# A change to a kernel

A Trainium2 kernel in raw Bass. Each change is traced through the code before it is run; then its result is given, and at the end why.

## The inputs

From the reference program:

~~~python
kernel_name = 'mk_gnn_ffn_d2_gnn_r8_9b8a14'
~~~

The reference program's inputs, by name, type and shape:

~~~text
x: float32 [1250, 512]
src: int32 [40000]
dst: int32 [40000]
L0_gnn_Ws_self: float32 [3, 512, 512]
L0_gnn_Ws_neigh: float32 [3, 512, 512]
L0_gnn_bs: float32 [3, 512]
L0_ffn_gate_w: float32 [16, 512]
L0_ffn_expert_bias: float32 [16]
L0_ffn_shared_gate_up: float32 [1024, 512]
L0_ffn_shared_down: float32 [512, 512]
L0_ffn_expert_gate_up: float32 [16, 1024, 512]
L0_ffn_expert_down: float32 [16, 512, 512]
L1_gnn_norm1_g: float32 [512]
L1_gnn_norm1_b: float32 [512]
L1_gnn_norm2_g: float32 [512]
L1_gnn_norm2_b: float32 [512]
L1_gnn_W_conv: float32 [512, 512]
L1_gnn_b_conv: float32 [512]
L1_gnn_Wq: float32 [512, 512]
L1_gnn_Wk: float32 [512, 512]
L1_gnn_Wv: float32 [512, 512]
L1_gnn_Wo: float32 [512, 512]
L1_gnn_proj: float32 [256, 64]
L1_ffn_input_patterns: float32 [256, 512]
L1_ffn_process_input_weights: float32 [1024, 256]
L1_ffn_process_values: float32 [1024, 256]
L1_ffn_output_input_weights: float32 [256, 256]
L1_ffn_output_patterns: float32 [256, 512]
~~~

## The kernel

This version passes the check below. Parts that the changes do not touch are left out, as marked.

~~~python
from contextlib import ExitStack
import concourse.bass as bass
import concourse.mybir as mybir
F32 = mybir.dt.float32
BF16 = mybir.dt.bfloat16
FP16 = mybir.dt.float16
I32 = mybir.dt.int32
U32 = mybir.dt.uint32
ALU = mybir.AluOpType
ACT = mybir.ActivationFunctionType
AX = mybir.AxisListType
N_TOK, D = 1250, 512
TP = 125
NT = N_TOK // TP
KD = D // 128
TOK_CHUNKS = [(0, 418), (418, 416), (834, 416)]
N_EDGES = 40000
ECH = N_EDGES // TP
EPAIR = ECH // 2
N_GNN = 3
LN_EPS, BN_EPS = 1e-5, 1e-5
N_EXP, TOP_K, D_FF = 16, 3, 512
SLOTS = 128
MIN_BLOCKS = -(-N_TOK * TOP_K // SLOTS)
MAX_BLOCKS = (N_TOK * TOP_K + N_EXP * SLOTS) // SLOTS
HEADS, DH, M_FEAT, N_DENSE = 8, 64, 256, 256
K_EPS = 1e-6
N_IN, N_PROC, D_PV, N_OUT, K_PROC = 256, 1024, 256, 256, 128
REPLACED = -3.0e38
class Lane:
    def __init__(self, sem):
        self.sem, self.steps, self.count, self.seen = sem, [], 0, {}
    def wait(self, *tokens):
        for t in tokens:
            if t is None:
                continue
            if isinstance(t, list):
                self.wait(*t)
                continue
            sem, value = t
            if self.seen.get(id(sem), 0) < value:
                self.seen[id(sem)] = value
                self.steps.append(lambda e, sem=sem, value=value: e.wait_ge(sem, value))
    def do(self, fn, *tokens):
        self.wait(*tokens)
        self.count += 1
        self.steps.append(lambda e: fn(e).then_inc(self.sem, 1))
        return (self.sem, self.count)
    def raw(self, fn, *tokens):
        self.wait(*tokens)
        self.steps.append(fn)
    def run(self, eng):
        for s in self.steps:
            s(eng)
class Landing:
    def __init__(self, sem):
        self.sem, self.total = sem, 0
    def dma(self, lane, out, in_, *tokens):
        lane.wait(*tokens)
        self.total += 16
        lane.steps.append(lambda e: e.dma_start(out, in_).then_inc(self.sem, 16))
        return (self.sem, self.total)
def build(nc, a, upto=9):
    ctx = ExitStack()
    with ctx:
        def sb(name, shape, dt=F32):
            return ctx.enter_context(nc.sbuf_tensor("sb_" + name, shape, dt))[:]
        def sem(name):
            return ctx.enter_context(nc.semaphore(name))
        PE, DVE, SC, POOL = (Lane(sem("done_" + n)) for n in ("pe", "dve", "act", "pool"))
        SP = Lane(sem("done_sp"))
        def landing(name):
            return Landing(sem("ld_" + name))
        x_res = sb("x_res", [TP, NT, D])
        a_reg = sb("a_reg", [128, NT * N_TOK])
        adj = a_reg[0:TP, :].rearrange("p (t n) -> p t n", n=N_TOK)
        htok = sb("htok", [TP, NT, D])
        hT = sb("hT", [128, KD, N_TOK])
        z_reg = sb("z_reg", [128, NT * D])
        z = z_reg[0:TP, :].rearrange("p (t n) -> p t n", n=D)
        w_reg = sb("w_reg", [128, 2, 6 * 1024])
        w_conv = sb("w_conv", [128, KD, D])
        blk = sb("blk", [128, 3584])
        ident = sb("ident", [128, 128])
        inv_deg = sb("inv_deg", [TP, NT])
# ... lines 86 to 92 left out
        tmp = blk[0:TP, 1536:2560].rearrange("p (l d) -> p l d", d=D)
        psum = ctx.enter_context(nc.psum_tensor("psum", [128, 8, 512], F32))
        bank_free = [None] * 8
        turn = [0]
        def bank(lo=0, hi=8):
            b = lo + turn[0] % (hi - lo)
            turn[0] += 1
            return b
        def group(out, pairs):
            def fn(e):
                for n, (l, r) in enumerate(pairs):
                    ins = e.matmul(out, l, r, start=(n == 0), stop=(n == len(pairs) - 1))
                return ins
            return fn
        def pipeline(n, *stages):
            for t in range(n + len(stages) - 1):
                for s in reversed(range(len(stages))):
                    if 0 <= t - s < n:
                        stages[s](t - s)
# ... lines 112 to 126 left out
        a_row = z_reg[0:TP, o:o + N_TOK]
        o += N_TOK
        assert o <= NT * D
        ld_edges = landing("edges")
        ld_edges.dma(SC, src_i, a["src"])
        edges_in = ld_edges.dma(SC, dst_i, a["dst"])
        ld_w0 = landing("w0")
# ... lines 134 to 137 left out
        wc_in = ld_wc.dma(SP, w_conv.rearrange("p k n -> p (k n)"), a["L1_gnn_W_conv"])
# ... lines 139 to 142 left out
        t_id = POOL.do(lambda e: e.affine_select(out=ident, in_=ident, compare_op=ALU.not_equal, fill=1.0,
                                                 base=0, pattern=[[-1, 128]], channel_multiplier=1), t_id0)
# ... lines 145 to 147 left out
                                 allow_small_or_imprecise_dtypes=True))
        t_iota = POOL.do(lambda e: e.iota(ramps[:, 1, :], [[-1, EPAIR]], base=EPAIR, channel_multiplier=0,
                                          allow_small_or_imprecise_dtypes=True))
        t_c0 = DVE.do(lambda e: e.memset(sel, 0.0))
        sel_flat = sel.rearrange("p a b -> p (a b)")
        DVE.do(lambda e: e.memset(sel_flat[:, 0:NT * NT:NT + 1], 1.0), t_c0)
        DVE.do(lambda e: e.memset(sel_flat[:, NT:NT * NT:NT + 1], -1.0))
        DVE.do(lambda e: e.memset(zeros, 0.0))
        DVE.do(lambda e: e.memset(ones_row, 1.0))
        t_const = DVE.do(lambda e: e.memset(eps, LN_EPS))
# ... lines 158 to 169 left out
        bank_free[6] = t
# ... lines 171 to 179 left out
        t_span = DVE.do(lambda e: e.tensor_scalar(span_i[:, 1:2], span[:, 0, 0:1], 1.0, None, ALU.max), t)
        def layer_norm(dst, src, ready):
            for i in range(NT):
                t = DVE.do(lambda e, i=i: e.bn_stats(stats[:, i, :], src[:, i, :]), ready[i])
            for i in range(NT):
                t2 = DVE.do(lambda e, i=i: e.bn_aggr(mv[:, i, :], stats[:, i, :]), t)
            t = SC.do(lambda e: e.activation(rstd, mv[:, :, 1], ACT.Sqrt, bias=eps[0:TP, :]), t2, t_const)
            t = DVE.do(lambda e: e.reciprocal(rstd, rstd), t)
            return [DVE.do(lambda e, i=i: e.tensor_scalar(dst[:, i, :], src[:, i, :], mv[:, i, 0:1],
                                                          rstd[:, i:i + 1], ALU.subtract, ALU.mult), t)
                    for i in range(NT)]
        def to_features(src, ready, free=None, relu=False, banks=(0, 8), engines=None):
            out = []
            for i in range(NT):
                out.append(turn_tile(src, i, ready[i], free, relu, banks))
            return out
        def turn_tile(src, i, ready, free, relu, banks=(0, 8), eng=None):
            b = bank(*banks)
            def fn(e):
                for k in range(KD):
                    ins = e.transpose(psum[:, b, k * TP:(k + 1) * TP], src[:, i, k * 128:(k + 1) * 128],
                                      ident[0:TP, 0:TP])
                return ins
            t = PE.do(fn, ready, bank_free[b], t_id)
            view = psum[:, b, 0:KD * TP].rearrange("p (k n) -> p k n", k=KD)
            dst = hT[:, :, i * TP:(i + 1) * TP]
            if relu:
                t = SC.do(lambda e: e.activation(dst, view, ACT.Relu), t, free)
            else:
                t = SC.do(lambda e: e.copy(dst, view), t, free)
            bank_free[b] = t
            return t
# ... lines 212 to 247 left out
            return ins
        ln_ready = layer_norm(htok, x_res, [[x_in, t_cnt]] * NT)
        dve_state, pe_state = {}, {}
        row_free = [None]
        adj_done = []
        def bucket_sum(b):
            pb = 3 * (b % 2)
            DVE.raw(lambda e: build_bucket_dve(e, b, dve_state), t_span, t_iota)
            t = PE.do(lambda e: build_bucket_pe(e, b, pe_state, pb), t_span, t_const,
                      [bank_free[pb + n] for n in range(3)])
            SC.wait(row_free[0])
            for n, (o, w) in enumerate(TOK_CHUNKS):
                t2 = SC.do(lambda e, n=n, o=o, w=w: e.activation(a_row[:, o:o + w], psum[0:TP, pb + n, 0:w], ACT.Copy,
                                                                accum_out=deg3[:, b, n:n + 1]), t)
            for n in range(3):
                bank_free[pb + n] = t2
            rows[b] = t2
        rows = {}
        def bucket_turn(b):
            for g, s0 in enumerate(range(0, NT, 4)):
                ns = min(4, NT - s0)
                q = 6 + turn[0] % 2
                turn[0] += 1
                def fn(e, s0=s0, ns=ns, q=q):
                    for s in range(ns):
                        ins = e.transpose(psum[0:TP, q, s * TP:(s + 1) * TP],
                                          a_row[:, (s0 + s) * TP:(s0 + s + 1) * TP], ident[0:TP, 0:TP])
                    return ins
                t = PE.do(fn, rows[b], bank_free[q], t_id)
                row_free[0] = t
                bank_free[q] = SC.do(lambda e, s0=s0, ns=ns, q=q: e.copy(
                    adj[:, s0:s0 + ns, b * TP:(b + 1) * TP],
                    psum[0:TP, q, 0:ns * TP].rearrange("p (s n) -> p s n", n=TP)), t)
            adj_done.append(bank_free[q])
        turned = to_features(htok, ln_ready)
        pipeline(NT, bucket_sum, bucket_turn)
        t = DVE.do(lambda e: e.tensor_reduce(inv_deg, deg3, AX.X, ALU.add), adj_done[-1])
        t = DVE.do(lambda e: e.tensor_scalar(inv_deg, inv_deg, 1.0, None, ALU.max), t)
        t_inv = DVE.do(lambda e: e.reciprocal(inv_deg, inv_deg), t)
        def z_tiles(w, ready, free):
            out = []
            for i in range(NT):
                b = bank()
                t = PE.do(group(psum[0:TP, b, :], [(hT[:, k, i * TP:(i + 1) * TP], w[:, k, :]) for k in range(KD)]),
                          ready[i], bank_free[b])
                cp = SC.do if i % 2 else DVE.do
                f = (lambda e, i=i, b=b: e.copy(z[:, i, :], psum[0:TP, b, :])) if i % 2 else \
                    (lambda e, i=i, b=b: e.tensor_copy(z[:, i, :], psum[0:TP, b, :]))
                bank_free[b] = cp(f, t, free)
                out.append(bank_free[b])
            return out
        def neigh_pairs(i):
            return [(adj[:, s, i * TP:(i + 1) * TP], z[:, s, :]) for s in range(NT)]
        h_ready, z_free, self_free = turned, adj_done[-1], [None, None]
        PE.wait(w0_in)
        for l in range(N_GNN):
            w_self, w_neigh = w_gnn[:, 2 * l], w_gnn[:, 2 * l + 1]
            z_ready = z_tiles(w_neigh, h_ready, z_free)
            last = l == N_GNN - 1
            new = {}
            def sums(i):
                bs, bn = bank(), bank()
                t_s = PE.do(group(psum[0:TP, bs, :], [(hT[:, k, i * TP:(i + 1) * TP], w_self[:, k, :])
                                                      for k in range(KD)] + [(ones_row, bias_rows[:, l, :])]),
                            bank_free[bs])
                t_n = PE.do(group(psum[0:TP, bn, :], neigh_pairs(i)), z_ready, bank_free[bn])
                t = SC.do(lambda e: e.copy(tmp[:, i % 2, :], psum[0:TP, bs, :]), t_s, self_free[i % 2])
                bank_free[bs] = t
                t = DVE.do(lambda e: e.scalar_tensor_tensor(htok[:, i, :], psum[0:TP, bn, :], inv_deg[:, i:i + 1],
                                                            tmp[:, i % 2, :], ALU.mult, ALU.add), t, t_n, t_inv)
                bank_free[bn] = self_free[i % 2] = t
                if last:
                    t = DVE.do(lambda e: e.tensor_tensor(x_res[:, i, :], x_res[:, i, :], htok[:, i, :], ALU.add), t)
                new[i] = t
            def turns(i):
                new[i] = turn_tile(htok, i, new[i], None, True)
            if last:
                pipeline(NT, sums)
            else:
# ... lines 327 to 329 left out
        x_ready = h_ready
        t_l0 = (PE.sem, PE.count)
        if upto >= 2:
# ... lines 333 to 346 left out
            rows_dram = nc.dram_tensor("rows", [N_TOK, D], F32).ap()
            list_dram = nc.dram_tensor("slot_tokens", [MAX_BLOCKS * SLOTS, 1], I32).ap()
            outs_dram = nc.dram_tensor("slot_outs", [MAX_BLOCKS * SLOTS, D], F32).ap()
# ... lines 350 to 364 left out
            def small(n, w=N_EXP * NT):
                return rt[:, n * w:(n + 1) * w]
            def by_tile(v):
                return v.rearrange("p (t n) -> p t n", t=NT)
# ... lines 369 to 380 left out
            before = sb("before", [TP, TP], BF16)
# ... lines 382 to 505 left out
            HF = D_FF // 2
# ... lines 507 to 624 left out
            RING = NT
# ... lines 626 to 639 left out
        if upto >= 3:
# ... lines 641 to 678 left out
                    def fn(e, w=w, f2=f2, b=b):
                        for f in range(2):
                            for k in range(KD):
                                c = (f2 * 2 + f) * 128
                                ins = e.matmul(psum[:, b, f * 256:(f + 1) * 256], w[:, k, c:c + 128], hT[:, k, 0:N_DENSE],
                                               start=(k == 0), stop=(k == KD - 1))
                        return ins
# ... lines 686 to 721 left out
                def fn(e):
                    for s in range(2):
                        ins = e.matmul(psum[:, b, s * 256:(s + 1) * 256], qk[n][rows, h // 2, s * 128:(s + 1) * 128],
                                       projT[rows, :], start=True, stop=True)
                    return ins
# ... lines 727 to 788 left out
                def fn_t(e):
                    for m in range(2):
                        for s in range(2):
                            ins = e.transpose(psum[:, bt, m * 256 + s * 128:m * 256 + (s + 1) * 128],
                                              qf[:, r, s, m * 128:(m + 1) * 128], ident)
                    return ins
# ... lines 795 to 814 left out
            for s in range(2):
                b = bank()
                def fn(e, s=s, b=b):
                    for k in range(KD):
                        ins = e.transpose(psum[:, b, k * 128:(k + 1) * 128], attn[:, s, k * 128:(k + 1) * 128], ident)
                    return ins
# ... lines 821 to 825 left out
            for i in range(4):
                b = bank()
                t = PE.do(group(psum[0:TP, b, :], [(attnT[:, k, i * TP:(i + 1) * TP], w_o[:, k, :]) for k in range(KD)]),
                          t_at, wb_in, bank_free[b])
                t_ha = bank_free[b] = SC.do(lambda e, i=i, b=b: e.copy(h_attn[:, i, :], psum[0:TP, b, :]), t,
                                            head[HEADS - 1]["out"])
            bst = s3[:, 0:72].rearrange("p (k c s) -> p k c s", k=KD, c=3)
            bmv = s3[:, 72:80].rearrange("p (k s) -> p k s", k=KD)
# ... lines 834 to 845 left out
            for k in range(KD):
                t_xn = DVE.do(lambda e, k=k: e.tensor_scalar(hT[:, k, :], hT[:, k, :], bsc[:, k:k + 1],
                                                             bsh[:, k:k + 1], ALU.mult, ALU.add), t, t_qkv)
            z_ready = z_tiles(w_conv, [[t_xn, wc_in]] * NT, head[HEADS - 1]["out"])
            ctmp = z_t = w_reg[0:TP, 0, 4096:5120].rearrange("p (r d) -> p r d", r=2)
            y_ready, ct_free = [], [None, None]
            for i in range(NT):
                b = bank()
                t = PE.do(group(psum[0:TP, b, :], neigh_pairs(i)), z_ready, bank_free[b])
                t = bank_free[b] = DVE.do(lambda e, i=i, b=b: e.scalar_tensor_tensor(
                    ctmp[:, i % 2, :], psum[0:TP, b, :], inv_deg[:, i:i + 1], rows3[:, 0, :], ALU.mult, ALU.add), t,
                    t_ha, norms_in)
# ... lines 858 to 861 left out
            adj_over = (PE.sem, PE.count)
            def token_mean(src, ready):
                b = bank()
                t = None
                for i in range(NT):
                    t = PE.do(lambda e, i=i: e.matmul(psum[0:TP, b, :], mean_w, src(i), start=(i == 0),
                                                      stop=(i == NT - 1)), ready[i], bank_free[b])
                return b, t
            bm, t_mean = token_mean(lambda i: htok[:, i, :], y_ready)
            c_ready, s_ready = [], []
            for i in range(NT):
                c_ready.append(DVE.do(lambda e, i=i: e.tensor_tensor(htok[:, i, :], htok[:, i, :], psum[0:TP, bm, :],
                                                                     ALU.subtract), t_mean))
                s_ready.append(SC.do(lambda e, i=i: e.square(z[:, i, :], htok[:, i, :]), c_ready[i], adj_over))
            bank_free[bm] = c_ready[-1]
            bv, t_var = token_mean(lambda i: z[:, i, :], s_ready)
            sc2 = ctmp[:, 0, :]
            t = bank_free[bv] = SC.do(lambda e: e.activation(sc2, psum[0:TP, bv, :], ACT.Sqrt, bias=eps[0:TP, :]),
                                      t_var, y_ready)
# ... lines 881 to 889 left out
        if upto >= 4:
            ld_d = landing("values")
            w_pv = w_conv.rearrange("p k n -> p (k n)").rearrange("p (k n) -> p k n", n=D_PV)
            t_zc = (PE.sem, PE.count)
            ld_d.dma(SP, w_conv.rearrange("p k n -> p (k n)"), a["w_values"], t_zc)
            w_oi_flat = a_reg[:, 10720:11232]
            w_oi_r = w_oi_flat.rearrange("p (k n) -> p k n", k=2)
            d_in = ld_d.dma(SP, w_oi_flat, a["w_oi"], adj_over)
            w_pi = w_reg[:, 1, 2048:4096].rearrange("p (k n) -> p k n", k=2)
            w_ip = w_reg[:, 1, 4096:5120].rearrange("p (k n) -> p k n", k=KD)
            w_op = w_reg[:, 1, 5120:6144].rearrange("p (k n) -> p k n", k=2)
            actsT = z_reg[:, 0:2 * N_TOK].rearrange("p (k n) -> p k n", k=2)
            ring3 = a_reg[0:TP, 0:3072].rearrange("p (r n) -> p r n", r=3)
            work = a_reg[0:TP, 3072:5120].rearrange("p (r n) -> p r n", r=2)
            wexp = a_reg[0:TP, 5120:7168].rearrange("p (r n) -> p r n", r=2)
            wT = a_reg[:, 7168:9168].rearrange("p (r k n) -> p r k n", r=2, k=8)
            agg = a_reg[0:TP, 9168:9680].rearrange("p (r n) -> p r n", r=2)
            aggT = a_reg[:, 9680:10180].rearrange("p (r k n) -> p r k n", r=2, k=2)
            outT = a_reg[:, 10180:10680].rearrange("p (r k n) -> p r k n", r=2, k=2)
            best = a_reg[0:TP, 10680:10712].rearrange("p (r n) -> p r n", r=4)
            negm = a_reg[0:TP, 10712:10716]
            wsum = a_reg[0:TP, 10716:10720]
            ln_ready = layer_norm(htok, x_res, x_ready)
            turned = to_features(htok, ln_ready)
            t_ia = []
# ... lines 915 to 920 left out
                        actsT[:, f, o:o + w], psum[:, b, 0:w], ACT.Gelu), t, t_var)
                    t_ia.append(bank_free[b])
            it = [{} for _ in range(NT)]
            def process(i):
                me, r = it[i], i % 3
                for half_ in range(2):
                    b = bank()
                    t = PE.do(group(psum[0:TP, b, :], [(actsT[:, k, i * TP:(i + 1) * TP],
                                                        w_pi[:, k, half_ * 512:(half_ + 1) * 512]) for k in range(2)]),
                              t_ia, bank_free[b])
                    bank_free[b] = me["acts"] = SC.do(lambda e, b=b, half_=half_: e.activation(
                        ring3[:, r, half_ * 512:(half_ + 1) * 512], psum[0:TP, b, :], ACT.Gelu), t, adj_over,
                        it[i - 3]["weights"] if i >= 3 else None)
            def choose(i):
                me, r, q = it[i], i % 3, i % 2
                acts, rest = ring3[:, r, :], work[:, q, :]
                src, t = acts, me["acts"]
                for n in range(K_PROC // 8):
                    top = best[:, 2 * q + n % 2, :]
                    t = DVE.do(lambda e, top=top, src=src: e.max(top, src), t)
                    if n == 0:
                        t_neg = DVE.do(lambda e, top=top: e.tensor_scalar(negm[:, q:q + 1], top[:, 0:1], -1.0, None,
                                                                         ALU.mult), t)
                        t_exp = SC.do(lambda e: e.activation(wexp[:, q, :], acts, ACT.Exp, bias=negm[:, q:q + 1]), t_neg,
                                      it[i - 2]["turned"] if i >= 2 else None)
                    t = DVE.do(lambda e, top=top, src=src: e.match_replace(rest, top, src, REPLACED), t)
                    src = rest
                me["weights"] = DVE.do(lambda e: e.scalar_tensor_tensor(
                    wexp[:, q, :], rest, REPLACED, wexp[:, q, :], ALU.is_equal, ALU.mult, accum_out=wsum[:, q:q + 1]),
                    t, t_exp)
                me["sum"] = DVE.do(lambda e: e.reciprocal(wsum[:, 2 + q:3 + q], wsum[:, q:q + 1]), me["weights"],
                                   it[i - 2]["agg"] if i >= 2 else None)
            def values(i):
                me, q = it[i], i % 2
                for g in range(2):
                    b = bank()
                    def fn(e, g=g, b=b):
                        for k in range(4):
                            c = (4 * g + k) * 128
                            ins = e.transpose(psum[:, b, k * TP:(k + 1) * TP], wexp[:, q, c:c + 128], ident[0:TP, 0:TP])
                        return ins
                    me["turned"] = t = PE.do(fn, me["weights"], bank_free[b])
                    t_w = bank_free[b] = SC.do(lambda e, g=g, b=b: e.copy(
                        wT[:, q, 4 * g:4 * g + 4, :], psum[:, b, 0:4 * TP].rearrange("p (k n) -> p k n", k=4)), t,
                        it[i - 2]["aggp"] if i >= 2 else None)
                b = bank()
                me["aggp"] = PE.do(group(psum[0:TP, b, 0:D_PV], [(wT[:, q, k, :], w_pv[:, k, :]) for k in range(8)]),
                                   t_w, d_in, bank_free[b])
                me["agg"] = bank_free[b] = SC.do(lambda e, b=b: e.activation(
                    agg[:, q, :], psum[0:TP, b, 0:D_PV], ACT.Copy, scale=wsum[:, 2 + q:3 + q]), me["aggp"], me["sum"])
                b = bank()
                def fn_t(e, b=b):
                    for k in range(2):
                        ins = e.transpose(psum[:, b, k * TP:(k + 1) * TP], agg[:, q, k * 128:(k + 1) * 128],
                                          ident[0:TP, 0:TP])
                    return ins
                t = PE.do(fn_t, me["agg"], bank_free[b])
                t = bank_free[b] = SC.do(lambda e, b=b: e.copy(
                    aggT[:, q], psum[:, b, 0:2 * TP].rearrange("p (k n) -> p k n", k=2)), t)
                b = bank()
                def fn_o(e, b=b):
                    for f in range(2):
                        for k in range(2):
                            ins = e.matmul(psum[:, b, f * TP:(f + 1) * TP], w_oi_r[:, k, f * 128:(f + 1) * 128],
                                           aggT[:, q, k, :], start=(k == 0), stop=(k == 1))
                    return ins
                t = PE.do(fn_o, t, bank_free[b])
                t = bank_free[b] = SC.do(lambda e, b=b: e.activation(
                    outT[:, q], psum[:, b, 0:2 * TP].rearrange("p (k n) -> p k n", k=2), ACT.Gelu), t)
                b = me["bank"] = bank()
                me["out"] = PE.do(group(psum[0:TP, b, :], [(outT[:, q, k, :], w_op[:, k, :]) for k in range(2)]), t,
                                  bank_free[b])
                bank_free[b] = me["out"]
            ld_out = landing("out")
            o_dram = a["out"].rearrange("(t p) d -> t p d", p=TP)
            def finish(i):
                b = it[i]["bank"]
                t = bank_free[b] = DVE.do(lambda e: e.tensor_tensor(x_res[:, i, :], x_res[:, i, :], psum[0:TP, b, :],
                                                                    ALU.add), it[i]["out"])
                ld_out.dma(SP, o_dram[i], x_res[:, i, :], t)
            pipeline(NT, process, choose, values, finish)
            SP.wait((ld_out.sem, ld_out.total))
        else:
            ld_out = landing("out")
            o_dram = a["out"].rearrange("(t p) d -> p t d", p=TP)
            SP.wait(x_ready)
            ld_out.dma(SP, o_dram[0:112], x_res[0:112])
            SP.wait(ld_out.dma(SP, o_dram[112:TP], x_res[112:TP]))
        block = ctx.enter_context(nc.Block())
        block.sync(SP.run)
# ... lines 1011 to 1045 left out
def kernel(**inputs):
# ... lines 1047 to 1051 left out
    aps = {n: nc.dram_tensor(n, list(v.shape), mybir.dt.from_np(v.dtype), kind="ExternalInput").ap()
           for n, v in arrays.items()}
    aps["out"] = nc.dram_tensor("out", [N_TOK, D], F32, kind="ExternalOutput").ap()
# ... lines 1055 to 1058 left out
~~~

## The check

Each version is built for the chip and then run in the instruction-level simulator with its race detector on. The run must end, and the outputs must be finite and agree with the reference within bounds. A version can fail by a data race, a semaphore race, a deadlock, NaN or inf, wrong values, a read of memory that it has not written, or a refusal by the build. The simulator fills memory that was never written with NaN and refuses most reads of bytes that still belong to an earlier tile.

## Change 1, to the kernel above

~~~diff
--- before.py
+++ after.py
@@ -26,6 +26,8 @@
 HEADS, DH, M_FEAT, N_DENSE = 8, 64, 256, 256
 K_EPS = 1e-6
 N_IN, N_PROC, D_PV, N_OUT, K_PROC = 256, 1024, 256, 256, 128
+FORCE_GENERAL = None
+BIG = 0
 REPLACED = -3.0e38
 class Lane:
     def __init__(self, sem):
@@ -49,6 +51,11 @@
     def raw(self, fn, *tokens):
         self.wait(*tokens)
         self.steps.append(fn)
+    def split(self, fn, *tokens):
+        self.wait(*tokens)
+        self.count += 1
+        self.steps.append(fn)
+        return (self.sem, self.count)
     def run(self, eng):
         for s in self.steps:
             s(eng)
@@ -72,12 +79,16 @@
         def landing(name):
             return Landing(sem("ld_" + name))
         x_res = sb("x_res", [TP, NT, D])
-        a_reg = sb("a_reg", [128, NT * N_TOK])
-        adj = a_reg[0:TP, :].rearrange("p (t n) -> p t n", n=N_TOK)
+        PITCH = TP + TP % 2
+        a_reg = sb("a_reg", [128, NT * NT * PITCH])
+        half_a = NT * NT * PITCH // 2
+        adj = [part.bitcast(BF16).rearrange("p (s t n) -> p s t n", s=NT, t=NT)
+               for part in (a_reg[0:TP, 0:half_a], a_reg[0:TP, half_a:])]
         htok = sb("htok", [TP, NT, D])
         hT = sb("hT", [128, KD, N_TOK])
         z_reg = sb("z_reg", [128, NT * D])
-        z = z_reg[0:TP, :].rearrange("p (t n) -> p t n", n=D)
+        z_part = [part.rearrange("p (t n) -> p t n", n=D)
+                  for part in (z_reg[0:TP, 0:NT * D // 2].bitcast(BF16), z_reg[0:TP, NT * D // 2:].bitcast(BF16))]
         w_reg = sb("w_reg", [128, 2, 6 * 1024])
         w_conv = sb("w_conv", [128, KD, D])
         blk = sb("blk", [128, 3584])
@@ -127,6 +138,13 @@
         a_row = z_reg[0:TP, o:o + N_TOK]
         o += N_TOK
         assert o <= NT * D
+        spare = htok.rearrange("p t n -> p (t n)")
+        w_row = NT * PITCH // 2
+        *parts4, lo_junk = (
+            spare[:, j * w_row:(j + 1) * w_row].bitcast(BF16).rearrange("p (t n) -> p t n", n=PITCH)[:, :, 0:TP]
+            for j in range(5))
+        a_parts = [parts4[0:2], parts4[2:4]]
+        a_row_t = a_row.rearrange("p (t n) -> p t n", n=TP)
         ld_edges = landing("edges")
         ld_edges.dma(SC, src_i, a["src"])
         edges_in = ld_edges.dma(SC, dst_i, a["dst"])
@@ -148,6 +166,12 @@
                                  allow_small_or_imprecise_dtypes=True))
         t_iota = POOL.do(lambda e: e.iota(ramps[:, 1, :], [[-1, EPAIR]], base=EPAIR, channel_multiplier=0,
                                           allow_small_or_imprecise_dtypes=True))
+        ident_b = sb("ident_b", [TP, TP], BF16)
+        lo_sum = sb("lo_sum", [TP, NT])
+        lo_flag = sb("lo_flag", [1, 1], I32)
+        ones_tp = sb("ones_tp", [TP, 1])
+        DVE.do(lambda e: e.tensor_copy(ident_b, ident[0:TP, 0:TP]), t_id)
+        DVE.do(lambda e: e.memset(ones_tp, 1.0))
         t_c0 = DVE.do(lambda e: e.memset(sel, 0.0))
         sel_flat = sel.rearrange("p a b -> p (a b)")
         DVE.do(lambda e: e.memset(sel_flat[:, 0:NT * NT:NT + 1], 1.0), t_c0)
@@ -193,11 +217,12 @@
             for i in range(NT):
                 out.append(turn_tile(src, i, ready[i], free, relu, banks))
             return out
-        def turn_tile(src, i, ready, free, relu, banks=(0, 8), eng=None):
+        def turn_tile(src, i, ready, free, relu, banks=(0, 8), row=None):
             b = bank(*banks)
+            row = i if row is None else row
             def fn(e):
                 for k in range(KD):
-                    ins = e.transpose(psum[:, b, k * TP:(k + 1) * TP], src[:, i, k * 128:(k + 1) * 128],
+                    ins = e.transpose(psum[:, b, k * TP:(k + 1) * TP], src[:, row, k * 128:(k + 1) * 128],
                                       ident[0:TP, 0:TP])
                 return ins
             t = PE.do(fn, ready, bank_free[b], t_id)
@@ -248,7 +273,7 @@
             return ins
         ln_ready = layer_norm(htok, x_res, [[x_in, t_cnt]] * NT)
         dve_state, pe_state = {}, {}
-        row_free = [None]
+        row_free, parts_free = [None], [None, None]
         adj_done = []
         def bucket_sum(b):
             pb = 3 * (b % 2)
@@ -261,48 +286,73 @@
                                                                 accum_out=deg3[:, b, n:n + 1]), t)
             for n in range(3):
                 bank_free[pb + n] = t2
-            rows[b] = t2
+            t_hi = SC.do(lambda e: e.copy(a_parts[b % 2][0], a_row_t), t2, parts_free[b % 2], turned)
+            row_free[0] = rows[b] = POOL.do(lambda e: e.tensor_tensor(a_parts[b % 2][1], a_row_t, a_parts[b % 2][0], ALU.subtract), t_hi)
+            rows[b] = [t_hi, rows[b]]
+            SC.do(lambda e: e.activation(lo_junk, a_parts[b % 2][1], ACT.Square, accum_out=lo_sum[:, b:b + 1]), rows[b])
         rows = {}
         def bucket_turn(b):
-            for g, s0 in enumerate(range(0, NT, 4)):
-                ns = min(4, NT - s0)
-                q = 6 + turn[0] % 2
-                turn[0] += 1
-                def fn(e, s0=s0, ns=ns, q=q):
-                    for s in range(ns):
-                        ins = e.transpose(psum[0:TP, q, s * TP:(s + 1) * TP],
-                                          a_row[:, (s0 + s) * TP:(s0 + s + 1) * TP], ident[0:TP, 0:TP])
-                    return ins
-                t = PE.do(fn, rows[b], bank_free[q], t_id)
-                row_free[0] = t
-                bank_free[q] = SC.do(lambda e, s0=s0, ns=ns, q=q: e.copy(
-                    adj[:, s0:s0 + ns, b * TP:(b + 1) * TP],
-                    psum[0:TP, q, 0:ns * TP].rearrange("p (s n) -> p s n", n=TP)), t)
+            for part in range(2):
+                for s0 in range(0, NT, 8):
+                    ns = min(8, NT - s0)
+                    q = 6 + turn[0] % 2
+                    turn[0] += 1
+                    out = psum[0:TP, q, :].bitcast(BF16)
+                    def fn(e, part=part, s0=s0, ns=ns, out=out):
+                        for s in range(ns):
+                            ins = e.transpose(out[:, s * PITCH:s * PITCH + TP], a_parts[b % 2][part][:, s0 + s, :], ident_b)
+                        return ins
+                    t = PE.do(fn, rows[b], bank_free[q], t_const)
+                    bank_free[q] = SC.do(lambda e, part=part, s0=s0, ns=ns, out=out: e.copy(
+                        adj[part][:, s0:s0 + ns, b, 0:TP],
+                        out[:, 0:ns * PITCH].rearrange("p (s n) -> p s n", n=PITCH)[:, :, 0:TP]), t)
+            parts_free[b % 2] = t
             adj_done.append(bank_free[q])
         turned = to_features(htok, ln_ready)
-        pipeline(NT, bucket_sum, bucket_turn)
+        pipeline(NT, bucket_sum, lambda b: None, bucket_turn)
         t = DVE.do(lambda e: e.tensor_reduce(inv_deg, deg3, AX.X, ALU.add), adj_done[-1])
         t = DVE.do(lambda e: e.tensor_scalar(inv_deg, inv_deg, 1.0, None, ALU.max), t)
         t_inv = DVE.do(lambda e: e.reciprocal(inv_deg, inv_deg), t)
-        def z_tiles(w, ready, free):
-            out = []
+        t = DVE.do(lambda e: e.tensor_reduce(lo_sum[:, 0:1], lo_sum, AX.X, ALU.add), adj_done[-1])
+        t = PE.do(lambda e: e.matmul(psum[0:1, 6, 0:1], lo_sum[:, 0:1], ones_tp, start=True, stop=True), t,
+                  bank_free[6])
+        t_flag = bank_free[6] = DVE.do(lambda e: e.tensor_scalar(lo_flag, psum[0:1, 6, 0:1], 1.0, None, ALU.min), t)
+        big = {}
+        def load_flag(e):
+            big["flag"] = e.value_load(lo_flag[0:1, 0:1], min_val=0, max_val=1)
+        PE.raw(load_flag, t_flag)
+        def z_tiles(w, ready, free, third, diff):
+            out, diff_free = [], [None, None]
+            parts = z_part + [third]
             for i in range(NT):
                 b = bank()
                 t = PE.do(group(psum[0:TP, b, :], [(hT[:, k, i * TP:(i + 1) * TP], w[:, k, :]) for k in range(KD)]),
                           ready[i], bank_free[b])
-                cp = SC.do if i % 2 else DVE.do
-                f = (lambda e, i=i, b=b: e.copy(z[:, i, :], psum[0:TP, b, :])) if i % 2 else \
-                    (lambda e, i=i, b=b: e.tensor_copy(z[:, i, :], psum[0:TP, b, :]))
-                bank_free[b] = cp(f, t, free)
-                out.append(bank_free[b])
-            return out
-        def neigh_pairs(i):
-            return [(adj[:, s, i * TP:(i + 1) * TP], z[:, s, :]) for s in range(NT)]
+                d = diff[:, i % 2, :]
+                t = SC.do(lambda e, i=i, b=b: e.copy(parts[0][:, i, :], psum[0:TP, b, :]), t, free)
+                t = bank_free[b] = DVE.do(lambda e, i=i, b=b, d=d: e.tensor_tensor(
+                    d, psum[0:TP, b, :], parts[0][:, i, :], ALU.subtract), t, diff_free[i % 2])
+                t = DVE.do(lambda e, i=i, d=d: e.tensor_copy(parts[1][:, i, :], d), t)
+                t = diff_free[i % 2] = POOL.do(lambda e, i=i, d=d: e.tensor_tensor(
+                    parts[2][:, i, :], d, parts[1][:, i, :], ALU.subtract), t)
+                out.append(t)
+            return out, parts
+        def neighbours(out, parts, i, *tokens):
+            def pairs(adj_parts):
+                return [(a_part[:, s, i, 0:TP], z_[:, s, :])
+                        for a_part in adj_parts for s in range(NT) for z_ in parts]
+            def fn(e):
+                with e.If(big["flag"] > BIG):
+                    group(out, pairs(adj))(e).then_inc(PE.sem, 1)
+                with e.Else():
+                    group(out, pairs(adj[:1]))(e).then_inc(PE.sem, 1)
+            return PE.split(fn, *tokens)
         h_ready, z_free, self_free = turned, adj_done[-1], [None, None]
         PE.wait(w0_in)
+        htok_third = htok[:, 5:NT, :].rearrange("p t n -> p (t n)").bitcast(BF16).rearrange("p (t n) -> p t n", n=D)
         for l in range(N_GNN):
             w_self, w_neigh = w_gnn[:, 2 * l], w_gnn[:, 2 * l + 1]
-            z_ready = z_tiles(w_neigh, h_ready, z_free)
+            z_ready, parts = z_tiles(w_neigh, h_ready, z_free, htok_third, htok[:, 3:5, :])
             last = l == N_GNN - 1
             new = {}
             def sums(i):
@@ -310,17 +360,19 @@
                 t_s = PE.do(group(psum[0:TP, bs, :], [(hT[:, k, i * TP:(i + 1) * TP], w_self[:, k, :])
                                                       for k in range(KD)] + [(ones_row, bias_rows[:, l, :])]),
                             bank_free[bs])
-                t_n = PE.do(group(psum[0:TP, bn, :], neigh_pairs(i)), z_ready, bank_free[bn])
+                t_n = neighbours(psum[0:TP, bn, :], parts, i, z_ready, bank_free[bn])
+                r = i % 3
                 t = SC.do(lambda e: e.copy(tmp[:, i % 2, :], psum[0:TP, bs, :]), t_s, self_free[i % 2])
                 bank_free[bs] = t
-                t = DVE.do(lambda e: e.scalar_tensor_tensor(htok[:, i, :], psum[0:TP, bn, :], inv_deg[:, i:i + 1],
-                                                            tmp[:, i % 2, :], ALU.mult, ALU.add), t, t_n, t_inv)
+                t = DVE.do(lambda e: e.scalar_tensor_tensor(htok[:, r, :], psum[0:TP, bn, :], inv_deg[:, i:i + 1],
+                                                            tmp[:, i % 2, :], ALU.mult, ALU.add), t, t_n, t_inv,
+                           new.get(i - 3))
                 bank_free[bn] = self_free[i % 2] = t
                 if last:
-                    t = DVE.do(lambda e: e.tensor_tensor(x_res[:, i, :], x_res[:, i, :], htok[:, i, :], ALU.add), t)
+                    t = DVE.do(lambda e: e.tensor_tensor(x_res[:, i, :], x_res[:, i, :], htok[:, r, :], ALU.add), t)
                 new[i] = t
             def turns(i):
-                new[i] = turn_tile(htok, i, new[i], None, True)
+                new[i] = turn_tile(htok, i, new[i], None, True, row=i % 3)
             if last:
                 pipeline(NT, sums)
             else:
@@ -827,6 +879,7 @@
                 b = bank()
                 t = PE.do(group(psum[0:TP, b, :], [(attnT[:, k, i * TP:(i + 1) * TP], w_o[:, k, :]) for k in range(KD)]),
                           t_at, wb_in, bank_free[b])
+                t_wo = t
                 t_ha = bank_free[b] = SC.do(lambda e, i=i, b=b: e.copy(h_attn[:, i, :], psum[0:TP, b, :]), t,
                                             head[HEADS - 1]["out"])
             bst = s3[:, 0:72].rearrange("p (k c s) -> p k c s", k=KD, c=3)
@@ -846,12 +899,13 @@
             for k in range(KD):
                 t_xn = DVE.do(lambda e, k=k: e.tensor_scalar(hT[:, k, :], hT[:, k, :], bsc[:, k:k + 1],
                                                              bsh[:, k:k + 1], ALU.mult, ALU.add), t, t_qkv)
-            z_ready = z_tiles(w_conv, [[t_xn, wc_in]] * NT, head[HEADS - 1]["out"])
-            ctmp = z_t = w_reg[0:TP, 0, 4096:5120].rearrange("p (r d) -> p r d", r=2)
+            ctmp = w_reg[0:TP, 0, 5120:6144].rearrange("p (r d) -> p r d", r=2)
+            conv_third = w_reg[0:TP, 0, 2048:2048 + NT * D // 2].bitcast(BF16).rearrange("p (t n) -> p t n", n=D)
+            z_ready, parts = z_tiles(w_conv, [[t_xn, wc_in]] * NT, t_wo, conv_third, ctmp)
             y_ready, ct_free = [], [None, None]
             for i in range(NT):
                 b = bank()
-                t = PE.do(group(psum[0:TP, b, :], neigh_pairs(i)), z_ready, bank_free[b])
+                t = neighbours(psum[0:TP, b, :], parts, i, z_ready, bank_free[b])
                 t = bank_free[b] = DVE.do(lambda e, i=i, b=b: e.scalar_tensor_tensor(
                     ctmp[:, i % 2, :], psum[0:TP, b, :], inv_deg[:, i:i + 1], rows3[:, 0, :], ALU.mult, ALU.add), t,
                     t_ha, norms_in)
@@ -869,12 +923,13 @@
                 return b, t
             bm, t_mean = token_mean(lambda i: htok[:, i, :], y_ready)
             c_ready, s_ready = [], []
+            squares = a_reg[0:TP, 0:NT * D].rearrange("p (t n) -> p t n", n=D)
             for i in range(NT):
                 c_ready.append(DVE.do(lambda e, i=i: e.tensor_tensor(htok[:, i, :], htok[:, i, :], psum[0:TP, bm, :],
                                                                      ALU.subtract), t_mean))
-                s_ready.append(SC.do(lambda e, i=i: e.square(z[:, i, :], htok[:, i, :]), c_ready[i], adj_over))
+                s_ready.append(SC.do(lambda e, i=i: e.square(squares[:, i, :], htok[:, i, :]), c_ready[i], adj_over))
             bank_free[bm] = c_ready[-1]
-            bv, t_var = token_mean(lambda i: z[:, i, :], s_ready)
+            bv, t_var = token_mean(lambda i: squares[:, i, :], s_ready)
             sc2 = ctmp[:, 0, :]
             t = bank_free[bv] = SC.do(lambda e: e.activation(sc2, psum[0:TP, bv, :], ACT.Sqrt, bias=eps[0:TP, :]),
                                       t_var, y_ready)
@@ -892,23 +947,31 @@
             w_pv = w_conv.rearrange("p k n -> p (k n)").rearrange("p (k n) -> p k n", n=D_PV)
             t_zc = (PE.sem, PE.count)
             ld_d.dma(SP, w_conv.rearrange("p k n -> p (k n)"), a["w_values"], t_zc)
-            w_oi_flat = a_reg[:, 10720:11232]
+            w_oi_flat = z_reg[:, 2500:3012]
             w_oi_r = w_oi_flat.rearrange("p (k n) -> p k n", k=2)
-            d_in = ld_d.dma(SP, w_oi_flat, a["w_oi"], adj_over)
+            d_in = ld_d.dma(SP, w_oi_flat, a["w_oi"], t_var)
             w_pi = w_reg[:, 1, 2048:4096].rearrange("p (k n) -> p k n", k=2)
             w_ip = w_reg[:, 1, 4096:5120].rearrange("p (k n) -> p k n", k=KD)
             w_op = w_reg[:, 1, 5120:6144].rearrange("p (k n) -> p k n", k=2)
             actsT = z_reg[:, 0:2 * N_TOK].rearrange("p (k n) -> p k n", k=2)
-            ring3 = a_reg[0:TP, 0:3072].rearrange("p (r n) -> p r n", r=3)
-            work = a_reg[0:TP, 3072:5120].rearrange("p (r n) -> p r n", r=2)
-            wexp = a_reg[0:TP, 5120:7168].rearrange("p (r n) -> p r n", r=2)
-            wT = a_reg[:, 7168:9168].rearrange("p (r k n) -> p r k n", r=2, k=8)
-            agg = a_reg[0:TP, 9168:9680].rearrange("p (r n) -> p r n", r=2)
-            aggT = a_reg[:, 9680:10180].rearrange("p (r k n) -> p r k n", r=2, k=2)
-            outT = a_reg[:, 10180:10680].rearrange("p (r k n) -> p r k n", r=2, k=2)
-            best = a_reg[0:TP, 10680:10712].rearrange("p (r n) -> p r n", r=4)
-            negm = a_reg[0:TP, 10712:10716]
-            wsum = a_reg[0:TP, 10716:10720]
+            acts = a_reg[0:TP, 0:NT * N_PROC].rearrange("p (t n) -> p t n", n=N_PROC)
+            wexp = a_reg[0:TP, 10240:12288].rearrange("p (r n) -> p r n", r=2)
+            rest = htok.rearrange("p t n -> p (t n)")[:, 0:2048].rearrange("p (r n) -> p r n", r=2)
+            junk = htok.rearrange("p t n -> p (t n)")[:, 2048:4096].rearrange("p (r n) -> p r n", r=2)
+            hT_flat = hT.rearrange("p k n -> p (k n)")
+            wT = hT_flat[:, 0:2000].rearrange("p (r k n) -> p r k n", r=2, k=8)
+            agg = hT_flat[0:TP, 2000:2512].rearrange("p (r n) -> p r n", r=2)
+            aggT = hT_flat[:, 2512:3012].rearrange("p (r k n) -> p r k n", r=2, k=2)
+            outT = hT_flat[:, 3012:3512].rearrange("p (r k n) -> p r k n", r=2, k=2)
+            ch = blk[0:TP, 0:400]
+            act_sum = ch[:, 0:2 * NT].rearrange("p (t h) -> p t h", h=2)
+            thr, step, cnt, left, cut, cut_cnt, x_max, neg_max, bad, w_sum, w_inv = (
+                ch[:, (2 + n) * NT:(3 + n) * NT] for n in range(11))
+            cand = ch[:, 150:150 + 17 * NT].rearrange("p (t n) -> p t n", n=17)
+            iota17 = ch[:, 330:347]
+            bad_i = blk[0:1, 400:400 + NT].bitcast(I32)
+            ones_col = blk[0:TP, 420:421]
+            top_s = blk[0:TP, 424:432]
             ln_ready = layer_norm(htok, x_res, x_ready)
             turned = to_features(htok, ln_ready)
             t_ia = []
@@ -921,35 +984,97 @@
                         actsT[:, f, o:o + w], psum[:, b, 0:w], ACT.Gelu), t, t_var)
                     t_ia.append(bank_free[b])
             it = [{} for _ in range(NT)]
+            t_blk3 = DVE.do(lambda e: e.memset(ones_col, 1.0), x_ready)
+            t_17 = POOL.do(lambda e: e.iota(iota17, [[1, 17]], base=0, channel_multiplier=0,
+                                            allow_small_or_imprecise_dtypes=True), x_ready)
+            GUESS = 1.17 / (N_PROC * 0.39894)
+            AIM = K_PROC - 8
+            SLOPE = 1.17 * N_PROC * 0.2059
             def process(i):
-                me, r = it[i], i % 3
-                for half_ in range(2):
+                me = it[i]
+                for h in range(2):
                     b = bank()
                     t = PE.do(group(psum[0:TP, b, :], [(actsT[:, k, i * TP:(i + 1) * TP],
-                                                        w_pi[:, k, half_ * 512:(half_ + 1) * 512]) for k in range(2)]),
+                                                        w_pi[:, k, h * 512:(h + 1) * 512]) for k in range(2)]),
                               t_ia, bank_free[b])
-                    bank_free[b] = me["acts"] = SC.do(lambda e, b=b, half_=half_: e.activation(
-                        ring3[:, r, half_ * 512:(half_ + 1) * 512], psum[0:TP, b, :], ACT.Gelu), t, adj_over,
-                        it[i - 3]["weights"] if i >= 3 else None)
+                    bank_free[b] = me["acts"] = SC.do(lambda e, b=b, h=h: e.activation(
+                        acts[:, i, h * 512:(h + 1) * 512], psum[0:TP, b, :], ACT.Gelu,
+                        accum_out=act_sum[:, i, h:h + 1]), t, adj_over, t_blk3)
+                me["max"] = DVE.do(lambda e: e.tensor_reduce(x_max[:, i:i + 1], acts[:, i, :], AX.X, ALU.max),
+                                   me["acts"])
+            for i in range(NT):
+                process(i)
+            BY_ACT = NT // 2
+            def counts(ready):
+                done = []
+                for i in range(NT):
+                    j = junk[:, 0, :] if i >= BY_ACT else junk[:, 1, :]
+                    if i < BY_ACT:
+                        done.append(SC.do(lambda e, i=i, j=j: e.activation(
+                            j, acts[:, i, :], ACT.Sign, bias=thr[:, i:i + 1], scale=-1.0,
+                            accum_out=cnt[:, i:i + 1]), ready, (SC.sem, SC.count)))
+                for i in range(BY_ACT, NT):
+                    done.append(DVE.do(lambda e, i=i, j=junk[:, 0, :]: e.tensor_scalar(
+                        j, acts[:, i, :], thr[:, i:i + 1], None, ALU.is_ge, ALU.add,
+                        accum_out=cnt[:, i:i + 1]), ready, it[i]["acts"], (DVE.sem, DVE.count)))
+                return DVE.do(lambda e: e.tensor_scalar(cnt[:, 0:BY_ACT], cnt[:, 0:BY_ACT], -0.5, N_PROC / 2,
+                                                        ALU.mult, ALU.add), done)
+            last_acts = it[NT - 1]["acts"]
+            t = DVE.do(lambda e: e.tensor_reduce(thr, act_sum, AX.X, ALU.add), last_acts)
+            t = DVE.do(lambda e: e.tensor_scalar(thr, thr, GUESS, None, ALU.mult), t)
+            t_step = DVE.do(lambda e: e.tensor_scalar(step, thr, 0.8 / SLOPE, None, ALU.mult), t)
+            for n in range(2):
+                t = counts(t)
+                t = DVE.do(lambda e: e.scalar_tensor_tensor(cnt, cnt, -float(AIM), step, ALU.add, ALU.mult), t, t_step)
+                t = DVE.do(lambda e: e.tensor_tensor(thr, thr, cnt, ALU.add), t)
+            t = counts(t)
+            DVE.do(lambda e: e.tensor_copy(cand[:, :, 0], thr), t)
+            t_left = DVE.do(lambda e: e.tensor_scalar(left, cnt, -1.0, float(K_PROC), ALU.mult, ALU.add), t)
+            t_nm = DVE.do(lambda e: e.tensor_scalar(neg_max, x_max, -1.0, None, ALU.mult), it[NT - 1]["max"])
+            s_w, s_gen = sem("weights"), sem("general")
             def choose(i):
-                me, r, q = it[i], i % 3, i % 2
-                acts, rest = ring3[:, r, :], work[:, q, :]
-                src, t = acts, me["acts"]
-                for n in range(K_PROC // 8):
-                    top = best[:, 2 * q + n % 2, :]
-                    t = DVE.do(lambda e, top=top, src=src: e.max(top, src), t)
-                    if n == 0:
-                        t_neg = DVE.do(lambda e, top=top: e.tensor_scalar(negm[:, q:q + 1], top[:, 0:1], -1.0, None,
-                                                                         ALU.mult), t)
-                        t_exp = SC.do(lambda e: e.activation(wexp[:, q, :], acts, ACT.Exp, bias=negm[:, q:q + 1]), t_neg,
-                                      it[i - 2]["turned"] if i >= 2 else None)
-                    t = DVE.do(lambda e, top=top, src=src: e.match_replace(rest, top, src, REPLACED), t)
-                    src = rest
-                me["weights"] = DVE.do(lambda e: e.scalar_tensor_tensor(
-                    wexp[:, q, :], rest, REPLACED, wexp[:, q, :], ALU.is_equal, ALU.mult, accum_out=wsum[:, q:q + 1]),
-                    t, t_exp)
-                me["sum"] = DVE.do(lambda e: e.reciprocal(wsum[:, 2 + q:3 + q], wsum[:, q:q + 1]), me["weights"],
-                                   it[i - 2]["agg"] if i >= 2 else None)
+                me, q = it[i], i % 2
+                me["exp"] = SC.do(lambda e: e.activation(wexp[:, q, :], acts[:, i, :], ACT.Exp,
+                                                         bias=neg_max[:, i:i + 1]), t_nm,
+                                  it[i - 2]["turned"] if i >= 2 else None)
+                r = rest[:, q, :]
+                t = DVE.do(lambda e: e.scalar_tensor_tensor(r, acts[:, i, :], thr[:, i:i + 1], acts[:, i, :],
+                                                            ALU.is_lt, ALU.mult), t_left,
+                           it[i - 2]["weights"] if i >= 2 else None)
+                t = DVE.do(lambda e: e.max(cand[:, i, 1:9], r), t)
+                t = DVE.do(lambda e: e.match_replace(r, cand[:, i, 1:9], r, REPLACED), t)
+                t = DVE.do(lambda e: e.max(cand[:, i, 9:17], r), t)
+                t = DVE.do(lambda e: e.scalar_tensor_tensor(junk[:, 1, 0:17], iota17, left[:, i:i + 1], cand[:, i, :],
+                                                            ALU.is_equal, ALU.mult, accum_out=cut[:, i:i + 1]), t, t_17)
+                t = DVE.do(lambda e: e.tensor_scalar(junk[:, 0, :], acts[:, i, :], cut[:, i:i + 1], None, ALU.is_ge,
+                                                     ALU.add, accum_out=cut_cnt[:, i:i + 1]), t)
+                t = DVE.do(lambda e: e.tensor_scalar(bad[:, i:i + 1], cut_cnt[:, i:i + 1], float(K_PROC), None,
+                                                     ALU.not_equal), t)
+                b = bank()
+                t = PE.do(lambda e: e.matmul(psum[0:1, b, 0:1], ones_col, bad[:, i:i + 1], start=True, stop=True), t,
+                          bank_free[b])
+                bank_free[b] = me["bad"] = SC.do(lambda e: e.copy(bad_i[:, i:i + 1], psum[0:1, b, 0:1]), t)
+            def weigh(i):
+                me, q = it[i], i % 2
+                r, w = rest[:, q, :], wexp[:, q, :]
+                def fn(e):
+                    failed = e.value_load(bad_i[0:1, i:i + 1], min_val=0, max_val=TP)
+                    with e.If(failed > 0 if FORCE_GENERAL is None else failed > FORCE_GENERAL):
+                        src = acts[:, i, :]
+                        for n in range(K_PROC // 8):
+                            e.max(top_s, src)
+                            e.drain()
+                            e.match_replace(r, top_s, src, REPLACED)
+                            e.drain()
+                            src = r
+                        e.scalar_tensor_tensor(w, r, REPLACED, w, ALU.is_equal, ALU.mult,
+                                               accum_out=w_sum[:, i:i + 1]).then_inc(s_w, 1)
+                    with e.Else():
+                        e.scalar_tensor_tensor(w, acts[:, i, :], cut[:, i:i + 1], w, ALU.is_ge, ALU.mult,
+                                               accum_out=w_sum[:, i:i + 1]).then_inc(s_w, 1)
+                DVE.raw(fn, me["bad"], me["exp"])
+                me["weights"] = me["sum"] = DVE.do(lambda e: e.reciprocal(w_inv[:, i:i + 1], w_sum[:, i:i + 1]),
+                                                   (s_w, i + 1))
             def values(i):
                 me, q = it[i], i % 2
                 for g in range(2):
@@ -967,7 +1092,7 @@
                 me["aggp"] = PE.do(group(psum[0:TP, b, 0:D_PV], [(wT[:, q, k, :], w_pv[:, k, :]) for k in range(8)]),
                                    t_w, d_in, bank_free[b])
                 me["agg"] = bank_free[b] = SC.do(lambda e, b=b: e.activation(
-                    agg[:, q, :], psum[0:TP, b, 0:D_PV], ACT.Copy, scale=wsum[:, 2 + q:3 + q]), me["aggp"], me["sum"])
+                    agg[:, q, :], psum[0:TP, b, 0:D_PV], ACT.Copy, scale=w_inv[:, i:i + 1]), me["aggp"], me["sum"])
                 b = bank()
                 def fn_t(e, b=b):
                     for k in range(2):
@@ -998,7 +1123,7 @@
                 t = bank_free[b] = DVE.do(lambda e: e.tensor_tensor(x_res[:, i, :], x_res[:, i, :], psum[0:TP, b, :],
                                                                     ALU.add), it[i]["out"])
                 ld_out.dma(SP, o_dram[i], x_res[:, i, :], t)
-            pipeline(NT, process, choose, values, finish)
+            pipeline(NT, choose, weigh, values, finish)
             SP.wait((ld_out.sem, ld_out.total))
         else:
             ld_out = landing("out")
~~~

### Trace

1. Hunks in order.
   - Constants `FORCE_GENERAL`, `BIG`; `Lane.split` counts one increment that its function must issue.
   - `a_reg` becomes 12600 words; `adj` is two bf16 halves; `z` becomes two bf16 halves of `z_reg`.
   - Views `a_parts`, `lo_junk` in `htok`; small tensors `ident_b`, `lo_sum`, `lo_flag`, `ones_tp`.
   - `turn_tile` gains `row`.
   - `bucket_sum` and `bucket_turn` split each row into hi and lo and transpose in bf16 on banks 6 and 7; the pipeline gains an empty stage.
   - `lo_flag` is reduced through bank 6 and loaded on PE.
   - `z_tiles` makes three parts; `neighbours` branches; `sums` uses `htok` rows 0 to 2.
   - Convolution: `t_wo`, `conv_third`, `ctmp` moved, `squares` in `a_reg`.
   - Last stage: new layout in `a_reg`, `hT`, `htok`, `blk`; threshold search, `choose`, `weigh`, semaphore `s_w`.

2. Shapes. PITCH = 126, `half_a` = 6300 words = 12600 bf16 = 10*10*126. `w_row` = 630, five views end at word 3150 of 5120. A transpose group of 8 uses 8*126 = 1008 of 1024 bf16 in a bank. The Trainium skill's PSUM page says a 2-byte transpose writes word pairs and pads an odd last element with zero; slots start at even offsets, so the pad falls on element 125, which `[:, :, 0:TP]` never reads. Input, identity and output are all bf16. Legal.

3. Can `a_parts` overwrite `htok` while the first features are read? `t_hi` waits on `turned`, whose SC tokens follow the PE transposes. POOL follows `t_hi`. Closed by `t2, parts_free[b % 2], turned`.

4. Slot reuse. Trip t runs `bucket_turn(t-2)` before `bucket_sum(t)`. For b=0 and b=1, `parts_free` is None; for b=2 it is the last transpose of bucket 0; for b=9 that of bucket 7. POOL's lo write waits only on `t_hi`, yet SC passed `parts_free` before that, so the order is transitive. The SC Square of bucket b-2 also reads that lo: `t_hi(b)` has a greater count on the SC semaphore than it. `lo_junk` written twice: `t_hi(b)` makes SC wait on `t2(b)`, a count past the Square of b-1, before the next Square. `a_row` reuse: `SC.wait(row_free[0])` is the POOL token, which also implies the hi copy ended. Nothing remains open there.

5. Who writes the constants? `ident_b` and `ones_tp` are written by DVE before `t_const` is counted; the bf16 transposes wait `t_const`. `lo_sum` has all ten columns written by Squares preceding `adj_done[-1]` on SC. The reduce, the matmul into bank 6 (waits `bank_free[6]`), the min to int32 and `PE.raw(load_flag, t_flag)` are chained. The counts are integers, so a nonzero lo gives at least 1 and the flag is exact.

6. `z_tiles`, first layer. SC waits `free`, writes part 0; DVE takes the difference into `htok[:, 3:5]`, words 1536 to 2560; POOL writes the third at words 2560 to 5120 (5120 bf16 = 10*512). `lo_junk` spans 2520 to 3150 and the a_parts lie below: all those accesses precede `adj_done[-1]`, which SC waited on. POOL touches SBUF only; DVE has one PSUM input. `diff_free` is the POOL reader, two trips back. Is `diff_free = [None, None]` a hole in the next layer? There the chain would be POOL, z_ready, PE, `z_free`, SC; the line that updates `z_free` is among the omitted ones, so it is not guessed at.

7. `sums` rows. i=0,1,2 write rows 0,1,2; i=3 waits `new.get(0)`, already `turns(0)`'s SC token since turns(t-1) is emitted before sums(t); i=9 waits new[6]. In the last layer it is the `x_res` add on DVE. Next layer's row 0 write waits `t_n`, whose `z_ready` depends on every turned tile. Rows 0 to 2 never meet the difference rows 3, 4 or the third. Closed.

8. `split` and the branch. Each branch ends in exactly one `.then_inc(PE.sem, 1)` on the last matmul, so the count matches on either path. The Trainium skill's TensorE page says MATMULs complete in program order, so it covers the 30 or 60 matmuls. The precision is three bf16 pieces, about 24 bits, against exact counts.

9. Convolution. `conv_third` is words 2048 to 4608, `ctmp` 5120 to 6144: disjoint. POOL reads `ctmp` as the difference before `z_ready`, and DVE reuses it after a PE token that waited on that. Whatever else sits in `w_reg` half 0 is declared in omitted lines; `t_wo` orders the PE reads. `squares` waits `adj_over`, after the last neighbour group. Does `acts` overwrite `squares` early? The Gelu waits a PE token later than the variance matmuls. Closed.

10. Last-stage layout. `acts` 0 to 10240, `wexp` to 12288, under 12600. `actsT` 0 to 2500, `w_oi` 2500 to 3012, both behind `t_var`. The `hT` views start being written after PE tokens later than the feature products. `ch`: fields end at 130, `cand` 150 to 320, `iota17` 330 to 347, then 400 to 410, 420, 424 to 432; disjoint. `t_blk3` and `t_17` wait `x_ready`; the earlier users of `blk` in that stage are omitted.

11. Search. Sign of (thr - x) sums to less minus greater, so -0.5*sum + 512 is the count. Each lane waits on its own count before reusing its junk row. `left` = 128 - count, `iota17` is 0 to 16, `cand[0]` is thr, `cand[j]` the j-th below: the cut keeps 128. Out of range gives cut 0, then `bad` is set and the general path recomputes by sixteen rounds of eight with a drain between dependent instructions; the Trainium skill's hang page does not bear on it, and its PSUM page says a drain waits for the engine to go idle.

12. `choose` and `weigh`. Trip t: finish(t-3), values(t-2), weigh(t-1), choose(t), so `it[i-2]["turned"]` and `["weights"]` exist at i=2 and i=9. `bad_i` is loaded after `me["bad"]`; exp is waited. Each branch adds one to `s_w`, awaited at i+1 = 1..10 by the only waiter. All waits name earlier emitted steps, so no cycle forms. The output bank carries `bank_free[b] = me["out"]`, a PE token; between values(i) and finish(i) only one bank is drawn by `choose`, so it is not reused.

13. Space grows by 400 bytes plus about 300 in small tensors; omitted allocations prevent a total.

14. No fault follows from the printed lines. The riskiest new access is POOL's lo write into `a_parts`, closed by `t_hi` carrying `parts_free[b % 2], turned`. Remaining doubt lies in omitted lines over `w_reg`, `blk` and `z_free`. The forecast is a pass.

Verdict before the run: it passes the check (chance of passing: 77 in 100).

### Result

The version passed the check.

## Why change 1 passed

A near version failed with a data race:

~~~text
RaceCondition: Single-core race (core 0)
WRITE(sb_htok) without proper synchronization with prior op READ(sb_htok) which is PE instruction #507, but this WRITE is only synchronized with PE instructions through #506.
Prior Instruction I-6669 :  PE Matmult wait:S[done_pool]>=6 out=[dt.bfloat16@psum_set+6144:[[8192, 125], [1, 125]]] in=[dt.bfloat16@sb_ident_b_set:[[125, 125], [1, 125]], dt.bfloat16@sb_htok_set:[[10240, 125], [1, 125]]] start_tensor_calc=True stop_tensor_calc=True is_transpose=True tile_size=(128, 128) tile_position=(0, 0) 
[cut]
~~~

From that version to this one:

~~~diff
--- before.py
+++ after.py
@@ -141,7 +141,8 @@
         spare = htok.rearrange("p t n -> p (t n)")
         w_row = NT * PITCH // 2
-        a_parts = [spare[:, j * w_row:(j + 1) * w_row].bitcast(BF16).rearrange("p (t n) -> p t n", n=PITCH)[:, :, 0:TP]
-                   for j in range(2)]
-        lo_junk = spare[:, 2 * w_row:3 * w_row].bitcast(BF16).rearrange("p (t n) -> p t n", n=PITCH)[:, :, 0:TP]
+        *parts4, lo_junk = (
+            spare[:, j * w_row:(j + 1) * w_row].bitcast(BF16).rearrange("p (t n) -> p t n", n=PITCH)[:, :, 0:TP]
+            for j in range(5))
+        a_parts = [parts4[0:2], parts4[2:4]]
         a_row_t = a_row.rearrange("p (t n) -> p t n", n=TP)
         ld_edges = landing("edges")
@@ -273,5 +274,5 @@
         ln_ready = layer_norm(htok, x_res, [[x_in, t_cnt]] * NT)
         dve_state, pe_state = {}, {}
-        row_free, parts_free = [None], [None]
+        row_free, parts_free = [None], [None, None]
         adj_done = []
         def bucket_sum(b):
@@ -286,8 +287,8 @@
             for n in range(3):
                 bank_free[pb + n] = t2
-            t_hi = SC.do(lambda e: e.copy(a_parts[0], a_row_t), t2, parts_free[0], turned)
-            row_free[0] = rows[b] = POOL.do(lambda e: e.tensor_tensor(a_parts[1], a_row_t, a_parts[0], ALU.subtract), t_hi)
+            t_hi = SC.do(lambda e: e.copy(a_parts[b % 2][0], a_row_t), t2, parts_free[b % 2], turned)
+            row_free[0] = rows[b] = POOL.do(lambda e: e.tensor_tensor(a_parts[b % 2][1], a_row_t, a_parts[b % 2][0], ALU.subtract), t_hi)
             rows[b] = [t_hi, rows[b]]
-            SC.do(lambda e: e.activation(lo_junk, a_parts[1], ACT.Square, accum_out=lo_sum[:, b:b + 1]), rows[b])
+            SC.do(lambda e: e.activation(lo_junk, a_parts[b % 2][1], ACT.Square, accum_out=lo_sum[:, b:b + 1]), rows[b])
         rows = {}
         def bucket_turn(b):
@@ -300,5 +301,5 @@
                     def fn(e, part=part, s0=s0, ns=ns, out=out):
                         for s in range(ns):
-                            ins = e.transpose(out[:, s * PITCH:s * PITCH + TP], a_parts[part][:, s0 + s, :], ident_b)
+                            ins = e.transpose(out[:, s * PITCH:s * PITCH + TP], a_parts[b % 2][part][:, s0 + s, :], ident_b)
                         return ins
                     t = PE.do(fn, rows[b], bank_free[q], t_const)
@@ -306,5 +307,5 @@
                         adj[part][:, s0:s0 + ns, b, 0:TP],
                         out[:, 0:ns * PITCH].rearrange("p (s n) -> p s n", n=PITCH)[:, :, 0:TP]), t)
-            parts_free[0] = t
+            parts_free[b % 2] = t
             adj_done.append(bank_free[q])
         turned = to_features(htok, ln_ready)
~~~

The weakest place is the life of the split row. `pipeline(NT, bucket_sum, lambda b: None, bucket_turn)` runs `bucket_turn(t-2)` just before `bucket_sum(t)`, so at each `bucket_sum` the previous bucket's row is still untransposed. Two pairs are needed. `a_parts[b % 2]`, waited through `parts_free[b % 2]`, gives that: `bucket_sum(2)` reuses pair 0 after `bucket_turn(0)`, and `bucket_sum(9)` reuses pair 1 after `bucket_turn(7)`.

The near version had one pair and one token. `bucket_sum(1)` waited on no transpose, because the token was still None, yet overwrote the pair that bucket 0's transposes, emitted at trip 2, read. `bucket_sum(2)` waited only on bucket 0's transposes, yet overwrote the pair that bucket 1's transposes, emitted at trip 3, read.

The message fits. Its PE read takes `sb_ident_b` and `sb_htok` with no offset, so it starts in the hi part, and its output at +6144 two-byte elements is the start of bank 6. The WRITE was ordered only through PE #506, not #507. The writer is not named; it is likely the SC hi copy of the next bucket.

The deciding rule, from the code and the message, is that a buffer overwritten by another engine than its last reader's needs a wait that covers that reader, directly or through another engine; a token taken before that reader is emitted cannot cover it. A chip run is not run.

The trace in hindsight. Step 4 decided it: it ran the two-trip lag by hand and found None for b=0 and b=1, bucket 0 for b=2 and bucket 7 for b=9. Recounted, these hold, as do 3150 of 5120 words, 1008 of 1024 slots, and 30 or 60 matmuls. Step 7 rested on left-out lines: the non-last layers' `pipeline` call is not printed. Step 6 left `z_free` open needlessly: the next layer's `z_tiles` matmuls follow the neighbour matmuls, which waited on `z_ready`, on the same PE queue, and SC waits for them. The result settles, for the simulator only and for the paths that ran on these inputs, the doubts about `w_reg`, `blk` and `z_free`.

To carry over. When a stage is added between the producer and consumer of a staging buffer, count how many items are live when the next write is emitted, and check that each slot's free token comes from the last reader of that same slot.
